# A change to a kernel

A Trainium2 kernel in raw Bass. Each change is traced through the code before it is run; then its result is given, and at the end why.

## The inputs

From the reference program:

~~~python
kernel_name = 'mk_seq_postln_d1_jaxref_r4_a902ff'
_drawn_inputs = setup_inputs
def setup_inputs(seed: int=0):
    np.random.seed(seed)
    _w = jnp.asarray
    def _L0_attn_setup():
        import jax, jax.numpy as jnp
        import numpy as np
        DIM = 256
        N_HEADS = 16
        HEAD_DIM = DIM // N_HEADS
        SCALE = HEAD_DIM ** (-0.5)
        key = jax.random.key(seed)
        k1, k2, k3 = jax.random.split(key, 3)
        x = jax.random.normal(k1, (4, 512, DIM), dtype=jnp.float32)
        w_qkv = jax.random.normal(k2, (DIM, 3 * DIM), dtype=jnp.float32) * DIM ** (-0.5)
        w_proj = jax.random.normal(k3, (DIM, DIM), dtype=jnp.float32) * DIM ** (-0.5)
        b_proj = jnp.zeros((DIM,), dtype=jnp.float32)
        return {'x': x, 'w_qkv': w_qkv, 'w_proj': w_proj, 'b_proj': b_proj}
    _L0_attn_in = _L0_attn_setup()
    def _L0_ffn_setup():
        import jax, jax.numpy as jnp
        import numpy as np
        B, C, D = (2, 512, 256)
        I = 512
        E, K = (8, 2)
        CF = 1.25
        key = jax.random.key(seed)
        k1, k2, k3, k4 = jax.random.split(key, 4)
        scale = 0.02
        return {'hidden_states': jax.random.normal(k1, (B, C, D), jnp.float32), 'Wg': jax.random.normal(k2, (E, D), jnp.float32) * scale, 'W1': jax.random.normal(k3, (E, D, 2 * I), jnp.float32) * scale, 'W2': jax.random.normal(k4, (E, I, D), jnp.float32) * scale}
    _L0_ffn_in = _L0_ffn_setup()
    _d = {'L0_attn_x': _L0_attn_in['x'], 'L0_attn_w_qkv': _L0_attn_in['w_qkv'], 'L0_attn_w_proj': _L0_attn_in['w_proj'], 'L0_attn_b_proj': _L0_attn_in['b_proj'], 'L0_ffn_Wg': _L0_ffn_in['Wg'], 'L0_ffn_W1': _L0_ffn_in['W1'], 'L0_ffn_W2': _L0_ffn_in['W2']}
    _x0 = _d['L0_attn_x']
    _d['L0_attn_x'] = jax.random.normal(jax.random.fold_in(jax.random.key(seed), 1), (32, 512, 256), dtype=_x0.dtype)
    del _x0
    return _d
def setup_inputs(seed=0):
    import zlib
    import numpy as np
    out = dict(_drawn_inputs(seed))
    spreads = {'L0_attn_b_proj': (0.0, 0.1)}
    factors = {'L0_ffn_Wg': 3.652, 'L0_ffn_W1': 3.188, 'L0_ffn_W2': 3.181}
    for name, (base, spread) in spreads.items():
        noise = np.random.default_rng([zlib.crc32(name.encode()), seed]).standard_normal(out[name].shape)
        drawn = base * np.exp(spread * noise) if base else spread * noise
        out[name] = jnp.asarray(drawn.astype(out[name].dtype))
    for name, factor in factors.items():
        out[name] = (out[name] * factor).astype(out[name].dtype)
    return out
~~~

## The kernel

This version passes the check below. Parts that the changes do not touch are left out, as marked.

~~~python
from contextlib import ExitStack
import concourse.bass as bass
from concourse import mybir
P = 128
TILES = 4
SEQ = P * TILES
DIM = 256
KT = DIM // P
HEADS = 16
HD = DIM // HEADS
GROUPS = 4
HG = HEADS // GROUPS
GP = HG * HD
TERMS = 3
STACK = TERMS * HD
AUG = 2
HALF = P // 2
PAIRS = HG // 2
UNITS = HG * TILES
ALL = GROUPS * UNITS
RING = 8
ROWS = 3
EXPERTS = 8
# ... lines 24 to 26 left out
SCALE = HD ** -0.5
EPS = 1e-5
ROW = DIM + 4
C_ID, C_DIFF, C_G1, C_E0 = DIM, DIM + 1, DIM + 2, DIM + 3
COL = 32
FAR = 1 << 20
F32 = mybir.dt.float32
F32R = mybir.dt.float32r
BF16 = mybir.dt.bfloat16
U32 = mybir.dt.uint32
ALU = mybir.AluOpType
ACT = mybir.ActivationFunctionType
# ... lines 39 to 58 stand in the diff
for c_, order_ in enumerate(ORDER):
    for step_ in order_:
        if isinstance(step_, int):
            STEPS.append(("pair", c_ // TILES, HG * (c_ % TILES) + step_))
        else:
            STEPS.append(("values" if step_ == "pv" else "round", c_, step_))
NAMES = [step_[2] for step_ in STEPS if step_[0] == "round"]
OFFSETS = {"xT": 1, "qk": 1, "v": 1, "turn": -1, "oT": -1, "proj": -1, "peak": 0,
# ... lines 67 to 73 stand in the diff
PIECES = [piece_ for n_ in NAMES for piece_ in pieces_of(n_)]
BY_DVE = [piece_ for piece_ in PIECES if piece_[0].rstrip("0123") in BY_DVE_KINDS]
BY_ACT = [piece_ for piece_ in PIECES if piece_ not in BY_DVE]
BANKS = 7
TURNS = []
for kind_, where_, which_ in STEPS:
    if kind_ == "pair":
        TURNS += [("rows", where_ * UNITS + which_), ("cols", where_ * UNITS + which_)]
    elif kind_ == "round":
        TURNS += [("round", piece_) for piece_ in pieces_of(which_)]
PLACE = {turn: i for i, turn in enumerate(TURNS)}
# ... lines 85 to 93 left out
def wait_emptied(engine, s_free, by_and_value):
    by, value = by_and_value
    wait(engine, s_free[by], value)
class Iteration:
    def __init__(self, pair, odd, n_seq, filling=False):
# ... lines 99 to 101 left out
        self.odd = odd % 2
        self.known = isinstance(pair, int)
        self.n_seq = n_seq
    def on(self, offset):
        return not self.known or 0 <= self.b + offset < self.n_seq
    def counted(self, last, shift, items, offset):
        total = 0
        for c in range(-1, self.b + shift + 1):
            for item in items:
                total += 0 <= c + offset(item) < self.n_seq
                if c == self.b + shift and item == last:
# ... lines 113 to 116 left out
    def emptied(self, name, shift=0, piece=-1):
        last = pieces_of(name)[piece]
        by = int(last in BY_DVE)
        return by, self.counted(last, shift, BY_DVE if by else BY_ACT, lambda piece: OFFSET[piece[0]])
    def pairs(self, offset):
        return (self.pair + (self.odd + offset) // 2) * 16 + 16
    def bank(self, turn):
        return (self.b * len(TURNS) + PLACE[turn]) % BANKS
    def before(self, turn):
        i, ago = PLACE[turn] - BANKS, 0
        while True:
            if i < 0:
                i, ago = i + len(TURNS), ago + 1
            kind, which = TURNS[i]
            if self.b - ago < -1:
                return "none", 0, 0
            off = 0 if kind == "rows" else OFFSET[which[0]] if kind == "round" else cols_of(which // UNITS)[1]
# ... lines 134 to 162 left out
def attention(nc, x, w_qkv, w_proj, b_proj, w_gate, x1_dram, table, stacks, probs, weights):
    n_seq = x.shape[0]
    cap = table.shape[0] // EXPERTS
    per = cap // SEQ
    assert cap % SEQ == 0 and per % 2 == 0 and per <= n_seq - 2
# ... lines 168 to 170 left out
    with ExitStack() as ctx:
        def sb(name, shape, dt=F32):
            return ctx.enter_context(nc.sbuf_tensor(name, shape, dt))
# ... lines 174 to 177 left out
        ps = [psum(f"ps{i}", [P, SEQ]) for i in range(BANKS)]
        ps_pv = psum("ps_pv", [P, SEQ])
        ident = sb("ident", [P, P])
        before = sb("before", [P, P], BF16)
# ... lines 182 to 184 left out
        w_in = sb("w_in", [P, KT, 3 * DIM])
        w_qk_hi = sb("w_qk_hi", [P, KT, 4, P], F32R)
        w_qk_lo = sb("w_qk_lo", [P, KT, 4, P], F32R)
        w_v_hi = sb("w_v_hi", [P, KT, DIM], F32R)
        w_v_lo = sb("w_v_lo", [P, KT, DIM], F32R)
        w_out = sb("w_out", [P, KT, DIM])
        bias = sb("bias", [P, DIM])
        gate_rows = sb("gate_rows", [EXPERTS, DIM])
        gate_t = sb("gate_t", [P, KT, COL])
        blank = sb("blank", [P, TILES, ROW])
        xs = [sb(f"xs{i}", [P, TILES, DIM]) for i in range(2)]
        xb = [sb(f"xb{i}", [P, TILES, DIM]) for i in range(2)]
        x_t = sb("x_t", [P, KT, SEQ])
        x_t_hi = sb("x_t_hi", [P, KT, SEQ], F32R)
        x_t_lo = sb("x_t_lo", [P, KT, SEQ], F32R)
        qk = [sb(f"qk{i}", [P, 2, SEQ]) for i in range(2)]
        v_part = sb("v_part", [P, SEQ])
        qk_hi = [sb(f"qk_hi{i}", [P, 4, SEQ], F32R) for i in range(2)]
        qk_lo = [sb(f"qk_lo{i}", [P, 4, SEQ], F32R) for i in range(2)]
        v = [sb(f"v{i}", [P, TILES, HEADS, HD + 1]) for i in range(2)]
        q_stack, k_stack = stacks[:GROUPS], stacks[GROUPS:]
        peak = [sb(f"peak{i}", [P, UNITS]) for i in range(2)]
# ... lines 207 to 214 stand in the diff
        stats = sb("stats", [P, TILES, 6])
        mv = sb("mv", [P, TILES, 2])
        var_eps = sb("var_eps", [P, TILES])
        rstd = sb("rstd", [P, TILES])
        row = [sb(f"row{i}", [P, TILES, ROW]) for i in range(2)]
        x1_t = sb("x1_t", [P, KT, SEQ])
        logit_t = sb("logit_t", [P, SEQ // 2])
        logit = sb("logit", [P, TILES, EXPERTS])
# ... lines 223 to 258 left out
        s_exp = sem("s_exp")
# ... lines 260 to 262 left out
        s_free = [sem("s_free_act"), sem("s_free_dve")]
        s_xhi, s_xlo = sem("s_xhi"), sem("s_xlo")
        s_hi, s_lo = sem("s_hi"), sem("s_lo")
        s_qk, s_v = sem("s_qk"), sem("s_v")
        s_rsum, s_o = sem("s_rsum"), sem("s_o")
# ... lines 268 to 283 left out
        def _(sp):
            sp.dma_start(xs[0][:].rearrange("p t c -> p (t c)"), x_rows[0]).then_inc(s_x[0], 16)
            sp.dma_start(w_in[:], w_qkv.rearrange("(k p) n -> p k n", p=P)).then_inc(s_weights, 16)
            sp.dma_start(w_out[:], w_proj.rearrange("(k p) n -> p k n", p=P)).then_inc(s_weights, 16)
            sp.dma_start(gate_rows[:], w_gate).then_inc(s_weights, 16)
            sp.dma_start(bias[:], b_proj.rearrange("(a n) -> a n", a=1).to_broadcast([P, DIM])).then_inc(s_weights, 16)
            sp.dma_start(xs[1][:].rearrange("p t c -> p (t c)"), x_rows[1]).then_inc(s_x[1], 16)
            def body(it):
                b = it.b
                for s in range(4):
                    g, off = (s + 1) % 4, 0 if s < 3 else 1
                    if it.on(off):
                        wait(sp, s_cols, (b + (off - 1)) * 64 + (UNITS * (g + 1)))
# ... lines 297 to 303 left out
                        for half_ in range(2):
                            part = slice(first + half_ * (GP // 2), first + (half_ + 1) * (GP // 2))
                            for r, (a, c) in enumerate([(hi, hi), (lo, hi), (hi, lo)]):
                                rows = slice(HALF * half_ + HD * r, HALF * half_ + HD * (r + 1))
                                sp.dma_start(q_stack[g][rows].bitcast(F32), a[part, m, :].bitcast(F32)).then_inc(s_stack[g], 16)
                                sp.dma_start(k_stack[g][rows].bitcast(F32), c[part, 2 + m, :].bitcast(F32)).then_inc(s_stack[g], 16)
                    g, off = (s - 1) % 4, 0 if s > 0 else -1
                    if it.on(off):
                        wait_emptied(sp, s_free, it.emptied(f"peak{g}"))
                        for half_ in range(2):
                            rows = slice(HALF * half_ + STACK, HALF * half_ + STACK + AUG)
                            sp.dma_start(q_stack[g][rows].bitcast(F32),
                                         peak_rows[g % 2][half_ * UNITS:(half_ + 1) * UNITS]).then_inc(s_aug[g], 16)
                    if s == 0 and it.on(-2):
                        wait(sp, s_x1, (b - 1) * TILES)
                        settle(sp, s_waited_sp)
                        sp.dma_start(x1_rows[b - 2], row[it.odd][:, :, 0:DIM]).then_inc(s_y, 16)
                    if s == 3 and it.on(2) and not (it.known and b < 0):
                        wait(sp, s_xb, b + 1)
                        settle(sp, s_waited_sp)
                        if it.on(0):
                            sp.wait_ge(s_full, it.full("xT", -1))
                            settle(sp, s_waited_sp)
                        sp.dma_start(xs[it.odd][:].rearrange("p t c -> p (t c)"), x_rows[b + 2]).then_inc(s_x[it.odd], 16)
                    if s == 3 and it.known and b == n_seq:
                        sp.wait_ge(s_pv, n_seq * UNITS)
# ... lines 330 to 340 left out
        def _(pool):
            pool.memset(ident[:], 0.0).then_inc(s_const, 1)
# ... lines 343 to 351 left out
            pool.affine_select(out=ident[:], in_=ident[:], compare_op=ALU.not_equal, fill=1.0, base=0,
# ... lines 353 to 357 left out
            for g in range(GROUPS):
                for half_ in range(2):
                    rows = slice(HALF * half_ + 32, HALF * half_ + HALF)
                    if g + half_ == 0:
                        pool.wait_ge(s_blank, 2)
                    else:
                        pool.wait_ge(s_pad, 2 * g + half_)
                    pool.memset(k_stack[g][rows].bitcast(F32), 1.0).then_inc(s_pad, 1)
            pool.wait_ge(s_pad, 2 * GROUPS)
# ... lines 367 to 372 stand in the diff
                        pool.tensor_copy(x_t_hi[:, n, :], x_t[:, n, :]).then_inc(s_xhi, 1)
                        pool.wait_ge(s_xhi, (b + 1) * KT + (n + 1))
                        pool.tensor_tensor(x_t_lo[:, n, :], x_t[:, n, :], x_t_hi[:, n, :].bitcast(F32),
# ... lines 376 to 381 stand in the diff
                        pool.tensor_copy(qk_hi[par][:, n, :], qk[n % 2][:, 0]).then_inc(s_hi, 1)
                        pool.wait_ge(s_hi, (b + 1) * 4 + (n + 1))
                        pool.tensor_tensor(qk_lo[par][:, n, :], qk[n % 2][:, 0], qk_hi[par][:, n, :].bitcast(F32),
                                           ALU.subtract).then_inc(s_lo, 1)
                if it.on(-2):
                    pool.wait_ge(s_slot, b - 1)
                    pool.wait_ge(s_fill, (b - 1) * (16 * EXPERTS) if it.filling else 16 * EXPERTS * per)
                    settle(pool, s_waited_pool)
                    for k in range(TOPK):
                        for t in range(TILES):
                            c = k * TILES + t
                            pool.indirect_dma_start(
                                table, bass.IndirectOffsetOnAxis(ap=slot[:, c:c + 1], axis=0), row[it.odd][:, t, :], None,
                                bounds_check=table.shape[0] - 1, oob_is_err=False).then_inc(s_scatter, 16)
                if it.on(-1):
                    pool.wait_ge(s_bn, 8 * b)
                    settle(pool, s_waited_pool)
                    pool.tensor_scalar(var_eps[:], mv[:, :, 1], EPS, None, ALU.add).then_inc(s_pool, 1)
                    pool.wait_ge(s_pool, 2 * b - 1)
                    pool.tensor_tensor(rstd[:], var_eps[:], half[:], ALU.pow).then_inc(s_pool, 1)
                    pool.wait_ge(s_pool, 2 * b)
                    wait(pool, s_scatter, (b - 2) * (16 * TOPK * TILES))
                    wait(pool, s_y, (b - 2) * 16)
                    settle(pool, s_waited_pool)
                    for t in range(0 if it.known and b == n_seq else TILES):
# ... lines 407 to 417 stand in the diff
                        wait_emptied(pool, s_free, it.emptied("proj1"))
                    pool.tensor_tensor(xb[(it.odd + 1) % 2][:], xs[1 - it.odd][:],
                                       bias[:].rearrange("p (a c) -> p a c", a=1).to_broadcast([P, TILES, DIM]),
                                       ALU.add).then_inc(s_xb, 1)
            iterations(pool, n_seq, body, per)
            pool.wait_ge(s_scatter, 16 * TOPK * TILES * n_seq)
        @block.tensor
        def _(pe):
            pe.wait_ge(s_weights, 64)
            pe.wait_ge(s_const, 8)
            for k in range(KT):
                last = pe.transpose(ps[0][:, k * EXPERTS:(k + 1) * EXPERTS], gate_rows[:, k * P:(k + 1) * P],
                                    ident[0:EXPERTS, 0:EXPERTS])
            last.then_inc(s_gate, 1)
# ... lines 432 to 434 left out
            def wait_bank(it, turn):
                kind, which, ago = it.before(turn)
                if kind == "rows":
                    wait(pe, s_max, (it.b - ago) * ALL + (which + 1))
                elif kind == "cols":
                    g, off = cols_of(which // UNITS)
                    wait(pe, s_exp, (it.b + (off - ago)) * ALL + (UNITS * g + which % UNITS + 1))
                elif kind == "round":
                    wait_emptied(pe, s_free, it.emptied(which[0], -ago, which[1]))
            def round_(it, name):
                b = it.b
                banks = [ps[it.bank(("round", piece))] for piece in pieces_of(name)]
                ps_m = banks[0]
                for piece in pieces_of(name):
                    wait_bank(it, ("round", piece))
                kind, n = name.rstrip("0123"), int(name[-1]) if name[-1].isdigit() else 0
                def result_of(earlier, shift=0):
                    wait_emptied(pe, s_free, it.emptied(earlier, shift))
                def turn_halves(tiles):
                    for i, tile in enumerate(tiles):
                        for a, bank in enumerate(banks):
                            part = slice(a * HALF, (a + 1) * HALF)
                            last = pe.transpose(bank[0:tile.shape[1], i * HALF:(i + 1) * HALF], tile[part],
                                                ident[part, part])
                    return last
                if kind == "peak":
                    pe.wait_ge(s_parts, (b + OFFSET[name]) * GROUPS + (n + 1))
                    last = pe.transpose(ps_m[0:2 * UNITS, 0:P], peak_parts[n % 2][:].bitcast(F32), ident[:])
                elif kind == "xT":
                    pe.wait_ge(s_x[1 - it.odd], it.pairs(1))
                    last = turn_halves([xs[1 - it.odd][:, t, k * P:(k + 1) * P] for k in range(KT) for t in range(TILES)])
                elif kind == "qk":
                    if n == 0:
                        pe.wait_ge(s_xlo, (b + 1) * KT + KT)
                    for k in range(KT):
                        for p, (w, tok) in enumerate([(w_qk_hi, x_t_hi), (w_qk_hi, x_t_lo), (w_qk_lo, x_t_hi)]):
                            for a, bank in enumerate(banks):
                                part = slice(a * HALF, (a + 1) * HALF)
# ... lines 473 to 478 stand in the diff
                            for p, (xt, w) in enumerate([(x_t_hi, w_v_hi), (x_t_hi, w_v_lo), (x_t_lo, w_v_hi)]):
                                for a, bank in enumerate(banks):
                                    part = slice(a * HALF, (a + 1) * HALF)
                                    last = pe.matmul(bank[:, t * DIM:(t + 1) * DIM], xt[part, k, tok], w[part, k, :],
# ... lines 483 to 489 stand in the diff
                elif kind == "proj":
                    if n == 0:
                        result_of("oT")
# ... lines 493 to 502 stand in the diff
                elif kind == "logit":
                    result_of("x1T")
                    for h in range(2):
                        for k in range(KT):
                            c = COL * (KT * h + k)
                            last = pe.matmul(ps_m[c:c + COL, 0:2 * P].rearrange("p (c q) -> p c q", c=2), gate_t[:, k, :],
                                             x1_t[:, k, :].rearrange("p (c h q) -> p h c q", c=2, h=2)[:, h],
                                             start=True, stop=True)
                elif kind == "logitT":
                    result_of("logit")
                    for c in range(2):
                        last = pe.transpose(ps_m[:, c * P:(c + 1) * P], logit_t[:, c * P:(c + 1) * P], ident[:])
                else:
                    pe.wait_ge(s_route, (b - 2) * ROUTE + COUNTED)
                    pe.matmul(ps_m[:, 0:EXPERTS], before[:], row_count[:], start=True, stop=False)
                    last = pe.matmul(ps_m[:, 0:EXPERTS], ones[:], carry[:], start=False, stop=True)
                last.then_inc(s_full, 1)
            def body(it):
                b = it.b
                def pair(s, j):
                    n = s * UNITS + j
                    if it.on(0):
# ... lines 525 to 528 left out
                        part = slice(HALF * half_, HALF * half_ + STACK)
                        pe.matmul(ps[it.bank(("rows", n))][:], q_stack[s][part, h, t * P:(t + 1) * P],
                                  k_stack[s][part, h, :], start=True, stop=True).then_inc(s_rows, 1)
                    g, off = cols_of(s)
                    if it.on(off):
# ... lines 534 to 536 left out
                        t, h, half_ = j // HG, j % HG // 2, j % 2
                        part = slice(HALF * half_, HALF * half_ + STACK + AUG)
                        pe.matmul(ps[it.bank(("cols", n))][:], k_stack[g][part, h, t * P:(t + 1) * P],
                                  q_stack[g][part, h, :], start=True, stop=True).then_inc(s_cols, 1)
                def values(c):
# ... lines 542 to 544 left out
                    if it.on(off):
                        if t == 0:
                            wait(pe, s_pvout, (b + off) * GROUPS + g)
                            if g == 0:
                                pe.wait_ge(s_v, (b + off) * 2 + 2)
                        pe.wait_ge(s_exp, (b + off) * 64 + (16 * g + HG * (t + 1)))
                        par = (it.odd + off) % 2
                        for h in range(HG):
                            last = pe.matmul(ps_pv[32 * h:32 * h + HD + 1, :], v[par][:, t, HG * g + h, :],
                                             probs[:, (HG * t + h) % RING, :], start=t == 0, stop=t == TILES - 1)
                        last.then_inc(s_pv, 1)
                for kind, where, which in STEPS:
                    if kind == "pair":
                        pair(where, which)
                    elif kind == "values":
                        values(where)
                    elif it.on(OFFSET[which]):
                        round_(it, which)
            iterations(pe, n_seq, body)
        @block.scalar
        def _(act):
            def body(it):
                b = it.b
                def copy_out(out, in_):
                    act.copy(out, in_).then_inc(s_free[0], 1)
                def by_half(x_t, a):
                    return x_t[:].rearrange("p k (t a q) -> p a (k t) q", a=2, q=HALF)[:, a]
                def empty(name):
                    banks = [ps[it.bank(("round", piece))] for piece in pieces_of(name)]
# ... lines 574 to 580 left out
                    elif kind == "xT":
                        wait(act, s_xlo, b * KT + KT)
                    elif kind == "v":
                        wait(act, s_v, (b + 1) * 2 + n)
                    elif kind == "qk":
                        wait(act, s_lo, (b + 1) * 4 + (n - 1))
                    elif kind == "turn":
                        wait(act, s_o, (b + OFFSET[name]) * GROUPS + n)
                    act.wait_ge(s_full, it.full(name))
                    if kind == "peak":
                        copy_out(peak_rows[n % 2][:], banks[0][0:2 * UNITS, 0:P])
                    elif kind == "qk":
                        for a in range(2):
                            copy_out(qk[n % 2][:, a], banks[a][:])
                    elif kind == "v":
                        copy_out(v[(it.odd + 1) % 2][:, 2 * n:2 * n + 2, :, 0:HD],
                                 banks[0][:].rearrange("p (t h d) -> p t h d", t=2, h=HEADS))
# ... lines 598 to 610 stand in the diff
                        if j % HG == 0:
                            wait(act, s_pv, (b + off) * 16 + (4 * g + j // HG - 1))
                        act.wait_ge(s_cols, (b + off) * 64 + (16 * g + j + 1))
                        act.activation(probs[:, j % RING, :], ps[it.bank(("cols", s * UNITS + j))][:], ACT.Exp,
                                       scale=SCALE).then_inc(s_exp, 1)
                def values_out(s):
                    g, off = cols_of(s - 1) if s else (1, -1)
                    if it.on(off):
                        act.wait_ge(s_pv, (b + off) * 16 + (4 * g + 4))
                        before_ = {0: ("turn0", -1), 1: ("turn1", 0), 2: ("turn2", 0), 3: ("turn3", 0)}[s]
                        if (b + off) * 4 + g > 0:
                            act.wait_ge(s_full, it.full(*before_))
                        act.copy(pv[:], ps_pv[:]).then_inc(s_pvout, 1)
                for kind, where, which in STEPS:
                    if kind == "pair":
                        exponential(where, which)
                        if where == 2 and which == 4 and it.on(-2):
                            act.wait_ge(s_route, (b - 2) * ROUTE + LED)
                            act.activation(e_lead[:], lead[:], ACT.Exp).then_inc(s_lead, 1)
                    elif kind == "round":
                        if pieces_of(which)[0] in BY_ACT and it.on(OFFSET[which]):
                            empty(which)
                    elif where % TILES == 0:
                        values_out(where // TILES)
# ... lines 635 to 640 left out
        def _(dve):
            dve.memset(gate_t[:], 0.0).then_inc(s_zero, 1)
            dve.wait_ge(s_weights, 64)
            def split_weights(part):
                for m in range(4):
                    for g in range(2):
                        for k in range(KT):
                            raw = w_in[:, k, m * P + g * GP:m * P + (g + 1) * GP].rearrange("p (h a r) -> p a r h",
                                                                                            h=PAIRS, a=2)
                            cols = slice(g * GP, (g + 1) * GP)
                            part(*[w[:, k, m, cols].rearrange("p (a r h) -> p a r h", a=2, h=PAIRS)
                                   for w in (w_qk_hi, w_qk_lo)], raw)
                return part(w_v_hi[:], w_v_lo[:], w_in[:, :, 2 * DIM:])
# ... lines 654 to 659 left out
            dve.tensor_copy(gate_t[:, :, 0:EXPERTS],
                            ps[0][:, 0:KT * EXPERTS].rearrange("p (k e) -> p k e", k=KT)).then_inc(s_gate, 1)
            for i in range(2):
                dve.memset(v[i][:, :, :, HD:HD + 1], 1.0)
            dve.memset(ps_pv[:], 0.0)
            dve.memset(carry[:], 0.0)
            dve.memset(count[:, 0, :], 0.0).then_inc(s_zero, 1)
            def body(it):
                b = it.b
                def full(name):
                    dve.wait_ge(s_full, it.full(name))
# ... lines 671 to 687 stand in the diff
                    bank = it.bank(("round", (f"proj{n}", 0)))
# ... lines 689 to 700 stand in the diff
                        dve.bn_stats(stats[:, t, :], y[:, t, :]).then_inc(s_bn, 1)
                def aggregates(n):
                    dve.wait_ge(s_bn, (b - 1) * 8 + (4 * n + 2))
                    settle(dve, s_waited_dve)
                    for t in (2 * n, 2 * n + 1):
                        dve.bn_aggr(mv[:, t, :], stats[:, t, :]).then_inc(s_bn, 1)
# ... lines 707 to 712 left out
                def route_top():
                    full("logitT")
                    bank = it.bank(("round", ("logitT", 0)))
                    halves = ps[bank][:, 0:2 * P].rearrange("p (t k e) -> p t e k", t=TILES, k=KT)
                    dve.tensor_reduce(logit[:], halves[:, :, 0:EXPERTS, :], AX.X, ALU.add).then_inc(s_free[1], 1)
                    wait_emptied(dve, s_free, it.emptied("logitT"))
                    settle(dve, s_waited_dve)
                    for t in range(TILES):
                        link(dve.max(top[:, t, :], logit[:, t, :]))
                def route_experts():
                    linked()
                    settle(dve, s_waited_dve)
                    for t in range(TILES):
                        link(dve.max_index(top_i[:, t, :], top[:, t, :], logit[:, t, :]))
                def route_chosen():
                    linked()
                    link(dve.tensor_copy(chosen[:], top_i[:, :, 0:TOPK].rearrange("p t k -> p k t")))
                def route_hot():
                    linked()
                    link(dve.tensor_tensor(
                        hot[:], number[:].rearrange("p (a e) -> p a e", a=1).to_broadcast([P, TOPK * TILES, EXPERTS]),
                        chosen[:].rearrange("p k (t a) -> p (k t) a", a=1).to_broadcast([P, TOPK * TILES, EXPERTS]),
                        ALU.is_equal))
                def route_both():
                    linked()
                    link(dve.tensor_tensor(both[:], hot[:, 0:TILES, :], hot[:, TILES:, :], ALU.add))
                def route_count(t):
                    linked()
                    link(dve.tensor_tensor(count[:, t, :], count[:, t - 1, :], both[:, t - 1, :], ALU.add))
                def route_total():
                    linked()
                    link(dve.tensor_tensor(row_count[:], count[:, TILES - 1, :], both[:, TILES - 1, :], ALU.add))
                    link(dve.tensor_tensor(lead[:], top[:, :, 1], top[:, :, 0], ALU.subtract))
                def route_place():
                    full("place")
                    bank = it.bank(("round", ("place", 0)))
                    base = ps[bank][:, 0:EXPERTS].rearrange("p (a e) -> p a e", a=1).to_broadcast([P, TILES, EXPERTS])
                    dve.tensor_tensor(pos_all[:], count[:], base, ALU.add).then_inc(s_free[1], 1)
                    link(dve.tensor_tensor(carry[:], carry[:], row_count[:], ALU.add))
                def route_own():
                    wait_emptied(dve, s_free, it.emptied("place"))
                    for k in range(TOPK):
                        link(dve.tensor_tensor(hot_pos[:, k * TILES:(k + 1) * TILES, :],
                                               hot[:, k * TILES:(k + 1) * TILES, :], pos_all[:], ALU.mult))
                def route_pos():
                    linked()
                    link(dve.tensor_reduce(pos[:], hot_pos[:], AX.X, ALU.add))
                def route_slots():
                    linked()
                    link(dve.tensor_scalar(over[:], pos[:], float(cap), float(FAR), ALU.is_ge, ALU.mult))
                    link(dve.scalar_tensor_tensor(slot_f[:], chosen[:].rearrange("p k t -> p (k t)"), float(cap),
                                                  pos[:], ALU.mult, ALU.add))
                def route_sum():
# ... lines 766 to 768 left out
                    link(dve.tensor_tensor(slot[:], slot_f[:], over[:], ALU.add))
                def route_gates(n):
                    if n == 0:
                        dve.wait_ge(s_lead, b - 1)
                        link(dve.tensor_scalar(e_sum[:], e_lead[:], 1.0, None, ALU.add))
                        return
                    linked()
                    if n == 1:
                        link(dve.reciprocal(g0[:], e_sum[:]))
                    elif n == 2:
                        link(dve.tensor_tensor(row[it.odd][:, :, C_G1], e_lead[:], g0[:], ALU.mult))
                    else:
                        link(dve.tensor_tensor(row[it.odd][:, :, C_DIFF], g0[:], row[it.odd][:, :, C_G1], ALU.subtract))
                        dve.tensor_copy(row[it.odd][:, :, C_E0], chosen[:, 0, :])
# ... lines 783 to 796 stand in the diff
                        dve.wait_ge(s_rows, b * ALL + (n + 1))
                        if j == 0:
                            wait(dve, s_parts, b * GROUPS + (s - 1))
                        half_, h, t = rows_unit(j)
                        u = (half_ * PAIRS + h) * TILES + t
                        dve.tensor_reduce(peak[s % 2][:, u:u + 1], ps[it.bank(("rows", n))][:], AX.X, ALU.max,
                                          negate=True).then_inc(s_max, 1)
                def peaks(s, part):
                    g, off = (s - 1) % 4, 0 if s > 0 else -1
                    if it.on(off):
                        parts = peak_parts[g % 2][:].rearrange("p (a r u) -> p a r u", a=2, r=AUG)
                        heads = peak[g % 2][:].rearrange("p (a u) -> p a u", a=2)
                        if part == 0:
                            if (b + off, g) >= (0, 2):
                                dve.wait_ge(s_full, it.full(f"peak{(g - 2) % 4}", -1 if g in (0, 3) else 0))
                            dve.wait_ge(s_max, b * ALL + s * UNITS)
# ... lines 813 to 815 left out
                            dve.tensor_tensor(parts[:, :, 1], heads, parts[:, :, 0].bitcast(F32),
                                              ALU.subtract).then_inc(s_parts, 1)
                for kind, where, which in STEPS:
                    if kind == "pair":
                        if (where, which) in route and it.on(-2):
                            route[where, which][0](*route[where, which][1:])
# ... lines 822 to 828 stand in the diff
                    elif kind == "round" and it.on(OFFSET[which]):
                        if which.startswith("proj"):
                            project(int(which[-1]))
                        elif which == "logitT":
                            route_top()
                        elif which == "place":
                            route_place()
                if it.known and b == n_seq:
# ... lines 837 to 839 left out
                    for t in range(TILES):
                        dve.tensor_scalar(row[1 - it.odd][:, t, 0:DIM], y[:, t, :], mv[:, t, 0:1], rstd[:, t:t + 1],
                                          ALU.subtract, ALU.mult).then_inc(s_x1, 1)
            iterations(dve, n_seq, body)
            for i, (raw_w, hi, lo) in enumerate(weights.pieces(0)):
                dve.wait_ge(s_whi, i + 1)
                dve.tensor_tensor(lo, raw_w, hi.bitcast(F32), ALU.subtract).then_inc(s_wlo, 1)
def experts(nc, table, weights, x1_dram):
    cap = table.shape[0] // EXPERTS
    per = cap // SEQ
    n_chunks = EXPERTS * per
    n_tokens = x1_dram.shape[0]
    assert cap % SEQ == 0 and per % 2 == 0 and EXPERTS % 2 == 0 and EXPERTS > 4 and per > 2
    WIDTH = DIM // QUARTERS
    chunk_x = table[:, 0:DIM].rearrange("(n b j) (a c) -> n a j b c", b=SEQ // BLOCK, j=BLOCK, a=QUARTERS)
    chunk_meta = table[:, DIM:ROW].rearrange("(n t p) c -> n p t c", p=P, t=TILES)
    with ExitStack() as ctx:
        def sb(name, shape, dt=F32):
            return ctx.enter_context(nc.sbuf_tensor(name, shape, dt))
# ... lines 859 to 862 left out
        ps_hid = [psum(f"ps_hid{i}", [P, 2, SEQ]) for i in range(2)]
        ps_out = psum("ps_out", [P, TILES, DIM])
        quarters = [sb(f"quarters{i}", [P, SEQ // BLOCK, WIDTH]) for i in range(2)]
        meta_rows = [sb(f"meta_rows{i}", [P, TILES, ROW - DIM]) for i in range(2)]
        turned = sb("turned", [P, KT, SEQ])
        x_hi = [sb(f"x_hi{i}", [P, KT, SEQ], F32R) for i in range(2)]
        x_lo = [sb(f"x_lo{i}", [P, KT, SEQ], F32R) for i in range(2)]
        w1_hi, w1_lo, w2_hi, w2_lo = weights.w1_hi, weights.w1_lo, weights.w2_hi, weights.w2_lo
        act_in = [sb(f"act_in{i}", [P, SEQ]) for i in range(2)]
        hid = [sb(f"hid{i}", [P, SEQ]) for i in range(2)]
        h_hi = [sb(f"h_hi{i}", [P, FT, SEQ], F32R) for i in range(2)]
        h_lo = [sb(f"h_lo{i}", [P, FT, SEQ], F32R) for i in range(2)]
        out = [sb(f"out{i}", [P, TILES, DIM]) for i in range(2)]
# ... lines 876 to 885 left out
        s_xlo = sem("s_xlo")
# ... lines 887 to 946 left out
        def _(pool):
            def add_out(buf, n):
# ... lines 949 to 951 left out
                for t in range(TILES):
                    pool.indirect_dma_start(
                        x1_dram, bass.IndirectOffsetOnAxis(ap=token[buf][:, t:t + 1], axis=0), out[buf][:, t, :], None,
                        bounds_check=n_tokens - 1, oob_is_err=False, compute_op=ALU.add).then_inc(s_add, 16)
# ... lines 956 to 969 left out
        def _(pe):
            def hidden(c, f):
                wait(pe, s_mul, c.n * FT + (f - 1))
                for part in range(2):
                    cols = slice(part * FF + f * P, part * FF + (f + 1) * P)
                    i = 0
                    for k in range(KT):
                        for w, xx in ((w1_hi, x_hi), (w1_lo, x_hi), (w1_hi, x_lo)):
                            last = pe.matmul(ps_hid[f % 2][:, part, :], w[c.par][k][:, cols], xx[c.odd][:, k, :],
                                             start=i == 0, stop=i == 3 * KT - 1)
                            i += 1
                last.then_inc(s_hid, 1)
            def output(par, buf, n):
                wait(pe, s_scaled, n * TILES)
                pe.wait_ge(s_hlo, n * FT + FT)
                for t in range(TILES):
                    i = 0
                    for f in range(FT):
                        for hh, w in ((h_hi, w2_hi), (h_hi, w2_lo), (h_lo, w2_hi)):
                            last = pe.matmul(ps_out[:, t, :], hh[buf][:, f, t * P:(t + 1) * P], w[par][:, f, :],
                                             start=i == 0, stop=i == 3 * FT - 1)
                            i += 1
                last.then_inc(s_out, 1)
            def body(k):
                if k.lead and not k.odd:
                    wait(pe, s_w, k.e * W_PIECES)
                pe.wait_ge(s_xlo, k.n * KT + KT)
# ... lines 997 to 1042 left out
        def _(dve):
            dve.memset(expert_no[:], -1.0).then_inc(s_eno, 1)
            def turn(buf, n, loads):
                dve.wait_ge(s_rows[buf], loads)
                wait(dve, s_xlo, n * KT)
# ... lines 1048 to 1050 left out
            def low_x(buf, n):
                for k in range(KT):
                    dve.wait_ge(s_xhi, n * KT + (k + 1))
                    dve.tensor_tensor(x_lo[buf][:, k, :], turned[:, k, :], x_hi[buf][:, k, :].bitcast(F32),
                                      ALU.subtract).then_inc(s_xlo, 1)
            def product(c, f):
                dve.wait_ge(s_gelu, c.n * FT + (f + 1))
                wait(dve, s_hlo, c.n * FT + (f - 1))
                dve.tensor_tensor(hid[f % 2][:], ps_hid[f % 2][:, 1, :], act_in[f % 2][:],
                                  ALU.mult).then_inc(s_mul, 1)
# ... lines 1061 to 1064 left out
            def meta(c):
                if c.lead and not c.odd:
                    dve.wait_ge(s_eno, c.e + 1)
                    dve.tensor_scalar(expert_no[:], expert_no[:], 1.0, None, ALU.add).then_inc(s_eno, 1)
# ... lines 1069 to 1072 left out
                dve.scalar_tensor_tensor(gate_part[:], r[:, :, C_E0 - DIM], expert_no[:, 0:1], r[:, :, C_DIFF - DIM],
                                         ALU.is_equal, ALU.mult).then_inc(s_gp, 1)
                dve.wait_ge(s_gp, c.n + 1)
                dve.tensor_tensor(gate[c.odd][:], gate_part[:], r[:, :, C_G1 - DIM], ALU.add)
                dve.tensor_copy(token[c.odd][:], r[:].bitcast(U32)[:, :, C_ID - DIM]).then_inc(s_meta, 1)
# ... lines 1078 to 1093 left out
def final_norm(nc, y_dram, out_dram):
# ... lines 1095 to 1098 left out
    with ExitStack() as ctx:
        def sb(name, shape, dt=F32):
            return ctx.enter_context(nc.sbuf_tensor(name, shape, dt))
# ... lines 1102 to 1144 left out
        def _(pool):
            pool.memset(half[:], -0.5).then_inc(s_half, 1)
            pool.wait_ge(s_half, 1)
            def body(i, r, q):
# ... lines 1149 to 1151 left out
                pool.tensor_scalar(var_eps[r][:], mv[r][:, :, 1], EPS, None, ALU.add).then_inc(s_eps, 1)
# ... lines 1153 to 1156 left out
        def _(dve):
            def statistics(i, r, q):
# ... lines 1159 to 1165 left out
            def normalise(i, r, q):
                dve.wait_ge(s_rstd, i + 1)
                wait(dve, s_store[r], q * 16)
                for t in range(TILES):
                    dve.tensor_scalar(z[r][:, t, :], y[r][:, t, :], mv[r][:, t, 0:1], rstd[r][:, t:t + 1],
                                      ALU.subtract, ALU.mult).then_inc(s_norm, 1)
# ... lines 1172 to 1211 left out
~~~

## The check

Each version is built for the chip and then run in the instruction-level simulator with its race detector on. The run must end, and the outputs must be finite and agree with the reference within bounds. A version can fail by a data race, a semaphore race, a deadlock, NaN or inf, wrong values, a read of memory that it has not written, or a refusal by the build. The simulator fills memory that was never written with NaN and refuses most reads of bytes that still belong to an earlier tile.

## Change 1, to the kernel above

~~~diff
--- before.py
+++ after.py
@@ -39,20 +39,20 @@
 AX = mybir.AxisListType
 ORDER = [
     [0, 1, "xT", 2, 3, "pv"],
-    [0, 1, "turn1", 2, 3, "peak3", "pv"],
     [0, 1, "x1T", 2, 3, "pv"],
-    [0, 1, 2, 3, "logit", "pv"],
-    [0, 1, "qk0", 2, 3, "logitT", "pv"],
-    [0, 1, "turn2", 2, 3, "peak0", "pv"],
+    [0, 1, "turn1", "peak3", 2, 3, "pv"],
+    [0, 1, "v0", 2, 3, "pv"],
+    [0, 1, "qk0", 2, 3, "logit", "pv"],
+    [0, 1, "logitT", "peak0", 2, 3, "pv"],
+    [0, 1, "turn2", 2, 3, "pv"],
     [0, 1, "qk1", 2, 3, "pv"],
     [0, 1, "qk2", 2, 3, "pv"],
     [0, 1, "qk3", 2, 3, "place", "pv"],
-    [0, 1, "turn3", 2, 3, "peak1", "pv"],
+    [0, 1, "turn3", "peak1", 2, 3, "pv"],
     [0, 1, "oT", 2, 3, "pv"],
     [0, 1, "proj0", 2, 3, "pv"],
     [0, 1, "proj1", 2, 3, "pv"],
-    [0, 1, "turn0", 2, 3, "peak2", "pv"],
-    [0, 1, "v0", 2, 3, "pv"],
+    [0, 1, "turn0", "peak2", 2, 3, "pv"],
     [0, 1, "v1", 2, 3, "pv"],
 ]
 STEPS = []
@@ -67,7 +67,7 @@
            "x1T": -2, "logit": -2, "logitT": -2, "place": -2}
 OFFSET = {n: OFFSETS[n.rstrip("0123")] for n in NAMES}
 OFFSET["turn0"], OFFSET["peak3"] = 0, -1
-HALVED = ("xT", "x1T", "oT", "turn", "qk", "v", "proj")
+HALVED = ("xT", "x1T", "oT", "qk", "v")
 BY_DVE_KINDS = ("proj", "place", "logitT")
 def pieces_of(name):
     return [(name, i) for i in range(2 if name.rstrip("0123") in HALVED else 1)]
@@ -207,8 +207,8 @@
         peak_parts = [sb(f"peak_parts{i}", [P, 2 * UNITS], F32R) for i in range(2)]
         peak_rows = [sb(f"peak_rows{i}", [2 * UNITS, P]) for i in range(2)]
         pv = sb("pv", [P, SEQ])
-        pv_t = sb("pv_t", [P, 2, TILES * HALF])
-        rsum = sb("rsum", [P, 2, UNITS // 2])
+        pv_t = sb("pv_t", [P, SEQ])
+        rsum = sb("rsum", [P, UNITS])
         o = sb("o", [P, TILES, DIM])
         o_t = sb("o_t", [P, KT, SEQ])
         y = sb("y", [P, TILES, DIM])
@@ -367,6 +367,11 @@
             pool.wait_ge(s_weights, 64)
             def body(it):
                 b = it.b
+                def add_values(n):
+                    wait_emptied(pool, s_free, it.emptied(f"v{n}"))
+                    values = v[(it.odd + 1) % 2][:, 2 * n:2 * n + 2, :, 0:HD]
+                    pool.tensor_tensor(values, values, v_part[:].rearrange("p (t h d) -> p t h d", t=2, h=HEADS),
+                                       ALU.add).then_inc(s_v, 1)
                 if it.on(1):
                     for n in range(KT):
                         wait_emptied(pool, s_free, it.emptied("xT"))
@@ -376,6 +381,8 @@
                                            ALU.subtract).then_inc(s_xlo, 1)
                     par = (it.odd + 1) % 2
                     for n in range(4):
+                        if n == 1:
+                            add_values(0)
                         wait_emptied(pool, s_free, it.emptied(f"qk{n}"))
                         pool.tensor_tensor(qk[n % 2][:, 0], qk[n % 2][:, 0], qk[n % 2][:, 1], ALU.add).then_inc(s_qk, 1)
                         pool.wait_ge(s_qk, (b + 1) * 4 + (n + 1))
@@ -407,11 +414,7 @@
                         pool.tensor_scalar(row[1 - it.odd][:, t, 0:DIM], y[:, t, :], mv[:, t, 0:1], rstd[:, t:t + 1],
                                            ALU.subtract, ALU.mult).then_inc(s_x1, 1)
                 if it.on(1):
-                    for n in range(2):
-                        wait_emptied(pool, s_free, it.emptied(f"v{n}"))
-                        values = v[(it.odd + 1) % 2][:, 2 * n:2 * n + 2, :, 0:HD]
-                        pool.tensor_tensor(values, values, v_part[:].rearrange("p (t h d) -> p t h d", t=2, h=HEADS),
-                                           ALU.add).then_inc(s_v, 1)
+                    add_values(1)
                 if it.on(1):
                     pool.wait_ge(s_x[1 - it.odd], it.pairs(1))
                     if it.on(-1):
@@ -473,6 +476,8 @@
                                 last = pe.matmul(bank[:], w[part, k, n, :], tok[part, k, :], start=k + p == 0,
                                                  stop=(k, p) == (KT - 1, 2))
                 elif kind == "v":
+                    if n == 0:
+                        pe.wait_ge(s_xlo, (b + 1) * KT + KT)
                     for t in range(2):
                         tok = slice((2 * n + t) * P, (2 * n + t + 1) * P)
                         for k in range(KT):
@@ -483,7 +488,8 @@
                                                      start=k + p == 0, stop=(k, p) == (KT - 1, 2))
                 elif kind == "turn":
                     pe.wait_ge(s_pvout, (b + OFFSET[name]) * GROUPS + (n + 1))
-                    last = turn_halves([pv[:, t * P:(t + 1) * P] for t in range(TILES)])
+                    for t in range(TILES):
+                        last = pe.transpose(ps_m[:, t * P:(t + 1) * P], pv[:, t * P:(t + 1) * P], ident[:])
                 elif kind == "oT":
                     pe.wait_ge(s_o, (b + OFFSET["oT"]) * GROUPS + GROUPS)
                     last = turn_halves([o[:, t, k * P:(k + 1) * P] for k in range(KT) for t in range(TILES)])
@@ -493,10 +499,8 @@
                     for t in range(2):
                         tok = slice((2 * n + t) * P, (2 * n + t + 1) * P)
                         for k in range(KT):
-                            for a, bank in enumerate(banks):
-                                part = slice(a * HALF, (a + 1) * HALF)
-                                last = pe.matmul(bank[:, t * DIM:(t + 1) * DIM], o_t[part, k, tok], w_out[part, k, :],
-                                                 start=k == 0, stop=k == KT - 1)
+                            last = pe.matmul(ps_m[:, t * DIM:(t + 1) * DIM], o_t[:, k, tok], w_out[:, k, :],
+                                             start=k == 0, stop=k == KT - 1)
                 elif kind == "x1T":
                     pe.wait_ge(s_x1, (b - 1) * TILES)
                     last = turn_halves([row[it.odd][:, t, k * P:(k + 1) * P] for k in range(KT) for t in range(TILES)])
@@ -598,13 +602,12 @@
                         copy_out(v_part[:], banks[1][:])
                     elif kind == "logit":
                         copy_out(logit_t[:], banks[0][:, 0:2 * P])
+                    elif kind == "turn":
+                        copy_out(pv_t[:], banks[0][:])
                     else:
                         for a in range(2):
-                            if kind == "turn":
-                                copy_out(pv_t[:, a], banks[a][:, 0:TILES * HALF])
-                            else:
-                                copy_out(by_half({"xT": x_t, "x1T": x1_t, "oT": o_t}[kind], a),
-                                         banks[a][:].rearrange("p (i q) -> p i q", q=HALF))
+                            copy_out(by_half({"xT": x_t, "x1T": x1_t, "oT": o_t}[kind], a),
+                                     banks[a][:].rearrange("p (i q) -> p i q", q=HALF))
                 def exponential(s, j):
                     g, off = cols_of(s)
                     if it.on(off):
@@ -671,17 +674,13 @@
                 def turn(name, g):
                     beta = b + OFFSET[name]
                     dve.wait_ge(s_free[0], it.emptied(name)[1])
-                    sums = pv_t[:].rearrange("p a (u d) -> p a u d", d=32)
-                    dve.reciprocal(rsum[:], sums[:, :, :, HD]).then_inc(s_rsum, 1)
+                    dve.reciprocal(rsum[:], pv_t[:].rearrange("p (u d) -> p u d", d=32)[:, :, HD]).then_inc(s_rsum, 1)
                     dve.wait_ge(s_rsum, beta * GROUPS + (g + 1))
-                    for a in range(2):
-                        part = slice(g * GP + a * (GP // 2), g * GP + (a + 1) * (GP // 2))
-                        last = dve.tensor_tensor(
-                            o[:, :, part].rearrange("p t (h d) -> p t h d", h=2),
-                            pv_t[:, a].rearrange("p (t h d) -> p t h d", t=TILES, h=2)[:, :, :, 0:HD],
-                            rsum[:, a].rearrange("p (t h e) -> p t h e", t=TILES, e=1).to_broadcast([P, TILES, 2, HD]),
-                            ALU.mult)
-                    last.then_inc(s_o, 1)
+                    dve.tensor_tensor(
+                        o[:, :, g * GP:(g + 1) * GP].rearrange("p t (h d) -> p t h d", h=HG),
+                        pv_t[:].rearrange("p (t h d) -> p t h d", t=TILES, h=HG)[:, :, :, 0:HD],
+                        rsum[:].rearrange("p (t h a) -> p t h a", t=TILES, a=1).to_broadcast([P, TILES, HG, HD]),
+                        ALU.mult).then_inc(s_o, 1)
                 def project(n):
                     beta = b - 1
                     full(f"proj{n}")
@@ -689,12 +688,8 @@
                     tt = slice(2 * n, 2 * n + 2)
                     if n == 0:
                         wait(dve, s_x1, beta * TILES)
-                    other = it.bank(("round", (f"proj{n}", 1)))
                     dve.tensor_tensor(y[:, tt, :], ps[bank][:].rearrange("p (t c) -> p t c", t=2),
                                       xb[(it.odd + 1) % 2][:, tt, :], ALU.add).then_inc(s_free[1], 1)
-                    wait_emptied(dve, s_free, it.emptied(f"proj{n}", 0, 0))
-                    dve.tensor_tensor(y[:, tt, :], ps[other][:].rearrange("p (t c) -> p t c", t=2),
-                                      y[:, tt, :], ALU.add).then_inc(s_free[1], 1)
                 def statistics(n):
                     wait_emptied(dve, s_free, it.emptied(f"proj{n}"))
                     for t in (2 * n, 2 * n + 1):
@@ -783,14 +778,13 @@
                         link(dve.tensor_copy(row[it.odd][:].bitcast(U32)[:, :, C_ID], token[:]))
                         linked()
                         dve.tensor_scalar(token[:], token[:], float(SEQ), None, ALU.add).then_inc(s_slot, 1)
-                norm = {(3, 2): (statistics, 0), (3, 3): (aggregates, 0),
-                        (3, 6): (statistics, 1), (3, 7): (aggregates, 1)}
-                route = {(1, 6): (route_experts,), (1, 7): (route_chosen,), (1, 9): (route_hot,),
-                         (1, 10): (route_both,), (1, 11): (route_count, 1), (1, 13): (route_count, 2),
-                         (1, 14): (route_count, 3), (1, 15): (route_total,),
-                         (2, 6): (route_own,), (2, 7): (route_pos,), (2, 9): (route_slots,), (2, 10): (route_sum,),
-                         (2, 11): (route_gates, 0), (2, 13): (route_gates, 1), (2, 14): (route_gates, 2),
-                         (2, 15): (route_gates, 3)}
+                norm = {(3, 4): (statistics, 0), (3, 5): (aggregates, 0),
+                        (3, 8): (statistics, 1), (3, 9): (aggregates, 1)}
+                route = {(1, 9): (route_experts,), (1, 10): (route_chosen,), (1, 11): (route_hot,),
+                         (1, 12): (route_both,), (1, 13): (route_count, 1), (1, 14): (route_count, 2),
+                         (1, 15): (route_count, 3), (2, 1): (route_total,), (2, 9): (route_own,), (2, 10): (route_pos,),
+                         (2, 11): (route_slots,), (2, 12): (route_sum,), (2, 13): (route_gates, 0),
+                         (2, 14): (route_gates, 1), (2, 15): (route_gates, 2), (3, 1): (route_gates, 3)}
                 def reduction(s, j):
                     if it.on(0):
                         n = s * UNITS + j
@@ -822,7 +816,7 @@
                         reduction(where, which)
                         if which in (1, 2):
                             peaks(where, which - 1)
-                        if which == 7 and it.on(-1 if where < 3 else 0):
+                        if which == 11 and it.on(-1 if where < 3 else 0):
                             turn(f"turn{(where + 1) % 4}", (where + 1) % 4)
                         if (where, which) in norm and it.on(-1):
                             norm[where, which][0](norm[where, which][1])
~~~

### Trace

1. Inventory of the diff.
 - ORDER: x1T goes to cell 1, turn1/peak3 cell 2, v0 from cell 14 to cell 3, qk0/logit cell 4, logitT/peak0 cell 5, turn2 cell 6. turn3/peak1 stay in cell 10, turn0/peak2 go to 14. The PSUM rotation `ps[0..6]` changes through PLACE.
 - HALVED loses turn and proj, so each has one piece and one bank.
 - `pv_t` becomes [P, 512], `rsum` [P, 16].
 - Pool: `add_values` becomes a function. n=0 is called before qk1, n=1 at the old place; touches `v`, `v_part`, s_v.
 - PE: v0 gains an s_xlo wait; turn and proj use all 128 rows.
 - ACT: one turn copy. DVE: turn, project, and the norm and route tables.

2. Turn shapes. PE transposes four [128,128] tiles into 4*128 = 512 fp32 columns, one 2 KiB bank. ACT copies `banks[0][:]` to `pv_t`. DVE reads "p (u d)" with d=32, giving 16 sums for 16 `rsum` columns, and the 4 x 4 x 16 product fits `o`. The same ACT copy writes every byte of `pv_t` before `dve.wait_ge(s_free[0], it.emptied(name)[1])`. Shapes close.

3. Projection. `o_t[:, k, tok]` and `w_out[:, k, :]` contract 128 rows, with start on k=0 and stop on k=1. Output columns t*256 to t*256+256 stay in one bank. For t=1, the start clears bank bits only after t=0 has finished accumulating. By the Trainium skill's PSUM page, that clearing leaves data alone. DVE adds `xb` once, and one s_free increment matches the single piece.

4. Routing order. logitT is in cell 5, so its DVE work comes after pair (1,7), before route_experts at (1,9). route_total at (2,1) precedes ACT's e_lead at (2,4). It also precedes place in cell 9, after (2,7). route_own at (2,9) follows that. The last gate at (3,1) still increments s_slot before Pool's scatter wait. No cycle appears in these places. Statistics at (3,4) and (3,8) follow proj0 in cell 12 and proj1 in cell 13: proj0 sits after pair (3,1), proj1 after (3,5).

5. Now v0. OFFSET for v is 1, so iteration b produces values of sequence b+1. ACT writes `v[(it.odd + 1) % 2][:, 2 * n:2 * n + 2, :, 0:HD]`. There are two `v` buffers, so sequence b+1 takes the buffer of sequence b-1. Question: is sequence b-1 still being read at cell 3 of iteration b?

6. The readers. `values` uses `par = (it.odd + off) % 2`, and off=-1 gives the buffer (odd+1)%2. The body of cols_of is left out, but printed lines fix it. SP in block s waits for s_cols `(b + (off - 1)) * 64 + (UNITS * (g + 1))`, with g=(s+1)%4. Thus block 1 may reload stack 2 only after columns of (b-1, group 2), and block 2 reload stack 3 only after (b-1, group 3). values_out(0) names group 1 with off -1 directly. DVE drains turn1, turn2, turn3 of b-1 in blocks 0, 1, 2, and turn0 of b in block 3. Hence cols_of gives (2,-1), (3,-1), (0,0), (1,0) for blocks 0 to 3.

7. The lag. Lines 542 to 544 are left out. However, ACT calls values_out(s) at cell 4s and waits for `(b + off) * 16 + (4 * g + 4)`, the finished previous block. Exponentials of group 3, sequence b-1, are issued in cells 4 to 7 (block 1). A value product of tile t waits for s_exp through `HG * (t + 1)`. Therefore group 3 of b-1 reads `v` tiles 0 and 1 no earlier than the exponentials of cells 4 and 5, and with the one-cell lag in cells 5 and 6.

8. Numbers for b=1, with n_seq well above 2. In cell 3 ACT waits s_v for (1+1)*2+0 = 4, which only says Pool finished sequence 1. It waits full("v0"), then copies sequence 2 into v[0] tiles 0:2. PE in block 1 waits s_exp >= 0*64+16*3+4 = 52 and reads v[0] tile 0 for sequence 0, group 3. ACT's sixteen increments for that group follow its v0 copy in queue order. The old values of tiles 0 and 1 are therefore gone when PE needs them. In the earlier order v0 stood in cell 14, past cell 8, and this overlap was absent.

9. Is Pool's update ordered with those reads? add_values(0) follows the qk0 split. Its waits are emptied("qk0") and s_lo's predecessors, then `wait_emptied(pool, s_free, it.emptied("v0"))`, all from cells 3 and 4. It then reads and writes v[0] tiles 0:2. None of these waits covers the PE products of cells 5 and 6. In the other direction PE waits s_v only if `g == 0`, for sequence b, value 1*2+2 = 4; Pool's add for sequence 2 raises it to 5. PE's group-3 wait is s_exp alone at t>0, plus s_pvout at t=0. ACT's wait on s_lo for qk1 is in cell 7, after both reads. Its v1 wait on s_v is in cell 15. So no printed chain puts the Pool write before or after the PE reads.

10. Could the bank rotation supply the missing edge? wait_bank waits only s_max, s_exp or s_free, incremented by DVE and ACT. Between cells 4 and 6 ACT's empties are qk0, logit, peak0 and turn2; qk0's Pool wait is s_lo >= (b+1)*4-1 = 7, the previous sequence's work. None requires add_values(0) of this iteration. The Trainium skill's overview states that engines synchronise only through semaphores, so the pair stays unordered.

11. Other new accesses: v_part is copied for v1 only after s_v reaches (b+1)*2+1, so its reuse is ordered. `x_t_hi` for v0 is covered by the added s_xlo wait. Those two close.

12. Ranking: the Pool add to `v` against PE's reads of the same tiles is unordered from b=1, on every schedule. The overwritten values would also give wrong results, but those show only when outputs are compared. The forecast is a data race on `v`, with wrong values as the runner-up.

Verdict before the run: it fails with a data race (chance of passing: 4 in 100).

### Result

The version failed with a data race.

~~~text
RaceCondition: Single-core race (core 0)
WRITE(v0) without proper synchronization with prior op READ(v0) which is PE instruction #484, but this WRITE is only synchronized with PE instructions through #466.
Prior Instruction I-6000 :  PE Matmult wait:S[s_exp]>=52 out=[dt.float32@ps_pv_set:[[512, 17], [1, 512]]] in=[dt.float32@probs_set:[[4096, 128], [1, 512]], dt.float32@v0_set+204:[[1088, 128], [1, 17]]] start_tensor_calc=True stop_tensor_calc=False tile_size=(128, 32) tile_position=(0, 0) 
Current Instruction I-2861 :  PL TensorTensor wait:S[s_free_act]>=38 out=[dt.float32@v0_set:[[1088, 128], [17, 32], [1, 16]]] in=[dt.float32@v0_set:[[1088, 128], [17, 32], [1, 16]], dt.float32@v_part_set:[[512, 128], [1, 512]]] op=AluOpType.add  update:S[s_v]++1
~~~

## Trying a fix

Steps 8 and 9 found it: Pool's add waits for s_free_act>=38, which orders PE only through #466, while PE #484 (s_exp>=52) reads v0_set+204, tile 0, head 12. The v0 round must follow group 3's reads of tiles 0 and 1; its own s_full then supplies the order.

~~~diff
--- before.py
+++ after.py
@@ -42,9 +42,9 @@
     [0, 1, "x1T", 2, 3, "pv"],
     [0, 1, "turn1", "peak3", 2, 3, "pv"],
-    [0, 1, "v0", 2, 3, "pv"],
+    [0, 1, 2, 3, "pv"],
     [0, 1, "qk0", 2, 3, "logit", "pv"],
     [0, 1, "logitT", "peak0", 2, 3, "pv"],
     [0, 1, "turn2", 2, 3, "pv"],
-    [0, 1, "qk1", 2, 3, "pv"],
+    [0, 1, "v0", 2, 3, "qk1", "pv"],
     [0, 1, "qk2", 2, 3, "pv"],
     [0, 1, "qk3", 2, 3, "place", "pv"],
~~~

In cell 7 the v0 round follows PE's reads of tiles 0 and 1, likely in cells 5 and 6. ACT waits for its s_full before writing v, and Pool waits for ACT. Pool still meets v0 before qk1, and v1 stays in cell 15, so no cycle appears. The number of turns is unchanged, though the bank rotation moves. The remaining risks are the left-out lag of the value products and a fault hidden by this race. Chance of passing: 87 in 100.

The patched version passed the check.

The run confirms that v0 in cell 7 is ordered and finds no further fault; the patched version was not run on a chip. It is a cure. The forecast leaned on a likely lag, but printed lines suffice: ACT's wait at `if j % HG == 0:` before unit 12 demands group 3's first two value tiles, ahead of the v0 copy. Given up: v0 in cell 3. It still precedes its original cell 14.

## Why change 1 failed

The ACT copy and the Pool add that refill one of two `v` buffers must be ordered after the last product that reads the tiles they write. Placing the v0 round on PE after those products is one way to get that order. The rule comes from the message and the code. By step 8 ACT's v0 copy comes ahead of the group 3 exponentials that PE waits for, so PE reads overwritten values and a chip would be harmed too.

Before the change v0 stood in cell 14, beyond block 1, so its s_full already covered group 3's reads for ACT, and through ACT for Pool.

The trace in hindsight. The forecast was right, by the true cause. Steps 8 and 9 decided it.
False: step 1, "turn3/peak1 stay in cell 10": they stood in cell 9 before and move to 10. False: step 4, logitT's DVE work "comes after pair (1,7)": the list puts it after (1,5); route_experts at (1,9) is still later.
Steps 6 and 7 inferred `cols_of` and the one-cell lag of `values` over left-out lines; the message's read supports the mapping. The runner-up, wrong values, is absent from the patched version, since its v0 copy comes after the group 3 reads of tiles 0 and 1.

To carry over. When a producer round of a double-buffered operand moves earlier in a pipelined order, find the last group of the sequence two back that still reads the tiles it refills. Check that a wait on those reads stands before each engine that refills them.
